# A change to a kernel

A Trainium2 kernel in raw Bass. Each change is traced through the code before it is run; then its result is given, and at the end why.

## The inputs

From the reference program:

~~~python
kernel_name = 'mk_adaln_d1_jaxref_r4_6d898b'
~~~

The reference program's inputs, by name, type and shape:

~~~text
L0_attn_x: float32 [2, 2048, 256]
L0_attn_qkv_w: float32 [768, 256]
L0_attn_qkv_b: float32 [768]
L0_attn_proj_w: float32 [256, 256]
L0_attn_proj_b: float32 [256]
L0_ffn_gate_w: float32 [8, 256]
L0_ffn_gate_b: float32 [8]
L0_ffn_expert_bias: float32 [8]
L0_ffn_w1: float32 [8, 256, 1024]
L0_ffn_b1: float32 [8, 1024]
L0_ffn_w2: float32 [8, 1024, 256]
L0_ffn_b2: float32 [8, 256]
L0_c: float32 [2, 256]
L0_wmod: float32 [256, 1536]
~~~

## The kernel

This version passes the check below. Parts that the changes do not touch are left out, as marked.

~~~python
from contextlib import ExitStack
import numpy as np
import concourse.bass as bass
from concourse import mybir
ALU = mybir.AluOpType
ACT = mybir.ActivationFunctionType
AX = mybir.AxisListType.X
F32 = mybir.dt.float32
F32R = mybir.dt.float32r
I32 = mybir.dt.int32
U32 = mybir.dt.uint32
P = 128
B, N, D = 2, 2048, 256
# ... lines 14 to 24 left out
CH = 512
CHUNKS = N // CH
STEPS = UNITS * CHUNKS
# ... lines 28 to 31 left out
AHEAD = 2
class Ctx:
    pass
def open_sem(ctx, nc, stage):
    return lambda name: ctx.enter_context(nc.semaphore(f"{stage}_{name}"))
def open_mem(ctx, nc, stage):
    sb = lambda name, shape, dt=F32: ctx.enter_context(nc.sbuf_tensor(f"{stage}_{name}", shape, dt))
    ps = lambda name, shape, dt=F32: ctx.enter_context(nc.psum_tensor(f"{stage}_{name}", shape, dt))
    return sb, ps
def setup(nc, g):
    with ExitStack() as ctx:
        sem = open_sem(ctx, nc, "set")
        sb, ps = open_mem(ctx, nc, "set")
# ... lines 45 to 50 left out
        psm = [ps(f"psm{b}", [P, 6 * D]) for b in range(B)]
# ... lines 52 to 73 left out
        def _(act):
            act.wait_ge(s_c, 16)
            nc.scalar.activation(cs[:, 0, :], cT[:].rearrange("p k b -> p (k b)"), ACT.Exp, scale=-1.0).then_inc(s_exp, 1)
# ... lines 77 to 144 left out
def qkv_stage(nc, g):
    with ExitStack() as ctx:
        sem = open_sem(ctx, nc, "qkv")
        sb, ps = open_mem(ctx, nc, "qkv")
# ... lines 149 to 159 left out
        hi = [sb(f"hi{i}", [P, 4, CH], F32R) for i in range(2)]
        lo = [sb(f"lo{i}", [P, 4, CH], F32R) for i in range(2)]
        pst = [ps(f"pst{i}", [P, KD, P]) for i in range(2)]
        psq = [ps(f"psq{i}", [P, 1024]) for i in range(2)]
        psr = [ps(f"psr{i}", [P, 4, P]) for i in range(2)]
# ... lines 165 to 170 left out
        def _(sp):
# ... lines 172 to 186 left out
            with sp.Fori(0, B) as b:
                with sp.Fori(0, 2) as half:
                    m = 2 * b + half
                    for c in range(2):
                        sp.wait_ge(s_lo, GROUP * m + 4 * c + 4 + AHEAD)
                        sp.sem_inc(s_tick_sp)
                        cols = bass.ds(half * 2 * CH + c * CH, CH)
# ... lines 194 to 256 left out
        def _(dve):
            dve.wait_ge(s_par, 48)
            dve.sem_inc(s_lo, AHEAD)
# ... lines 260 to 272 left out
                        if r >= 2:
                            dve.wait_ge(s_rw, t - 1)
                        nc.vector.tensor_add(qk[:, r % 2, :], psq[r % 2][:, 0:2 * D], qb[:, 0:2 * D]).then_inc(s_qb, 1)
                        v = g.V[:].rearrange("p (b h) t e -> p b h t e", b=B)
                        nc.vector.tensor_add(
                            v[:, bass.ds(b, 1), :, bass.ds(8 * half + r, 1), :].rearrange("p o h u e -> p (o h u) e"),
                            psq[r % 2][:, 2 * D:3 * D].rearrange("p (h e) -> p h e", h=PAIRS),
                            qb[:, 2 * D:3 * D].rearrange("p (h e) -> p h e", h=PAIRS)).then_inc(s_vb, 1)
                    def rotate(r):
                        t = GROUP * m + r
                        src = qk[:, r % 2, :].rearrange("p (h e) -> p h e", h=2 * H)
                        dve.wait_ge(s_qb, t + 1)
                        nc.vector.tensor_mul(rc[:, r % 2, :].rearrange("p (h e) -> p h e", h=2 * H), src,
                                             tab[:, 0, bass.ds(8 * half + r, 1), :].to_broadcast([P, 2 * H, HD])).then_inc(s_rc, 1)
                        dve.wait_ge(s_rc, t + 1)
                        dve.wait_ge(s_rw, t + 1)
                        if r >= 2:
                            dve.wait_ge(s_rt, t - 1)
                        nc.vector.tensor_add(rq[:, r % 2, :], rc[:, r % 2, :], rw[:, r % 2, :]).then_inc(s_rq, 1)
                    def low_part(r):
                        t = GROUP * m + r
                        c, o = r // 4, (r % 4) * P
                        dve.wait_ge(s_hi, t + 1)
                        if r % 4 == 0:
                            dve.wait_ge(s_put[c], 64 * m + 16)
                        for q, scale in ((0, SCALE), (1, 1.0)):
                            last = nc.vector.scalar_tensor_tensor(
                                lo[c][:, 2 * q:2 * q + 2, o:o + P], psr[r % 2][:, 2 * q:2 * q + 2, :], scale,
                                hi[c][:, 2 * q:2 * q + 2, o:o + P].bitcast(F32), ALU.mult, ALU.subtract)
                        last.then_inc(s_lo, 1)
                    for k in range(GROUP + 2):
                        if k < GROUP:
                            normalise(k)
                        if 1 <= k <= GROUP:
                            add_bias(k - 1)
                            rotate(k - 1)
                        if k >= 2:
                            low_part(k - 2)
        @block.tensor
        def _(pe):
            pe.wait_ge(s_par, 48)
            with pe.Fori(0, T // GROUP) as m:
                def tiles_in(r):
                    t = GROUP * m + r
                    pe.wait_ge(s_hm, 2 * t + 2)
                    if r >= 2:
                        pe.wait_ge(s_hT, t - 1)
                    for k in range(KD):
                        last = nc.tensor.transpose(pst[r % 2][:, k, :], hm[:, r % 2, k * P:(k + 1) * P], g.ident[:])
                    last.then_inc(s_tr, 1)
                def project(r):
                    t = GROUP * m + r
                    pe.wait_ge(s_hT, t + 1)
                    if r >= 2:
                        pe.wait_ge(s_vb, t - 1)
                    for n0, n1 in ((0, 512), (512, QKV)):
                        for k in range(KD):
                            last = nc.tensor.matmul(psq[r % 2][:, n0:n1], hT[:, r % 2, k, :], wq[:, k, n0:n1],
                                                    start=k == 0, stop=k == KD - 1)
                    last.then_inc(s_q, 1)
                def tiles_out(r):
                    t = GROUP * m + r
                    pe.wait_ge(s_rq, t + 1)
                    pe.wait_ge(s_lo, t - 1 + AHEAD if r >= 2 else t - r + AHEAD)
                    for k in range(4):
                        last = nc.tensor.transpose(psr[r % 2][:, k, :], rq[:, r % 2, k * P:(k + 1) * P], g.ident[:])
                    last.then_inc(s_rt, 1)
                for k in range(GROUP + 2):
                    if k < GROUP:
                        tiles_in(k)
                    if 1 <= k <= GROUP:
                        project(k - 1)
                    if k >= 2:
                        tiles_out(k - 2)
def attention(nc, g):
    KT = N // P
    GROUPS = KT // 2
    EARLY = 2
    SLOTS = 8
    BODY = GROUP
# ... lines 353 to 358 stand in the diff
        sb, ps = open_mem(ctx, nc, "att")
        K = [sb(f"K{i}", [P, N], F32R) for i in range(2)]
        QM = [sb(f"QM{i}", [P, 2, CH], F32R) for i in range(2)]
        QE = [sb(f"QE{i}", [P, 2, CH], F32R) for i in range(2)]
        VU = [sb(f"VU{i}", [P, KT, 2, VW]) for i in range(2)]
        probs = sb("probs", [P, SLOTS, 2 * CH])
        mx = sb("mx", [P, 8, 4])
        m8 = sb("m8", [P, 8])
        mh = sb("mh", [P, 8], F32R)
        mt = sb("mt", [P, 4, P])
# ... lines 369 to 376 stand in the diff
        queries_in = [sem(f"queries_in{i}") for i in range(2)]
        queries_moved = sem("queries_moved")
        buffers_set = sem("buffers_set")
        sel_set = sem("sel_set")
        values_in = sem("values_in")
        max_products = sem("max_products")
        maxima = sem("maxima")
        chain = sem("chain")
        shifts_ready = sem("shifts_ready")
        shifts_turned = sem("shifts_turned")
        shifts_placed = sem("shifts_placed")
        scores = sem("scores")
        exps = sem("exps")
        pv_groups = sem("pv_groups")
        sums_out = sem("sums_out")
        gathered = sem("gathered")
        recips = sem("recips")
# ... lines 394 to 399 stand in the diff
            with eng.Fori(0, ITERS - 1) as it:
                body(it, False)
            body(ITERS - 1, True)
        @block.sync
        def _(sp):
            def hold(semaphore, value):
                sp.wait_ge(semaphore, value)
                sp.sem_inc(tick_sp)
            def rows(part, which, first, cols):
                return g.qkT[part][which, bass.ds(first, HD), cols]
            def load_keys(i, unit):
                for hh in range(2):
                    for at, part in ((0, 0), (16, 1), (34, 0)):
                        sp.dma_start(K[i][64 * hh + at:64 * hh + at + HD, :].bitcast(F32),
                                     rows(part, 1, unit * 2 * HD + HD * hh, slice(0, N))).then_inc(keys_in[i], 16)
            def load_queries(i, unit, c):
                for hh in range(2):
                    for at, part in ((0, 0), (16, 0), (34, 1)):
                        sp.dma_start(QM[i][64 * hh + at:64 * hh + at + HD, hh, :].bitcast(F32),
                                     rows(part, 0, unit * 2 * HD + HD * hh, slice(c * CH, (c + 1) * CH))
                                     ).then_inc(queries_in[i], 16)
            def move_queries(i):
                sp.dma_start(QE[i][:].bitcast(F32), QM[i][:].bitcast(F32)).then_inc(queries_moved, 16)
            hold(buffers_set, 8)
            load_keys(0, 0)
            load_queries(0, 0, 0)
            load_queries(1, 0, 1)
            load_keys(1, 1)
            hold(queries_in[0], 96)
            move_queries(0)
            hold(queries_moved, 16)
            hold(max_products, 32)
            load_queries(0, 0, 2)
            def body(it, last):
                for r in range(BODY):
                    s = BODY * it + r
                    if r % CHUNKS == 1 and not (last or r < CHUNKS):
                        hold(pv_groups, steps_done(s - 1))
                        load_keys(0, 2 * it + 2)
                    if not (last and r == BODY - 1):
                        n = (r + 1) // 2
                        hold(queries_in[(r + 1) % 2], 96 * (4 * it + n + 1))
                        hold(pv_groups, steps_done(s))
                        move_queries((r + 1) % 2)
                    if not (last and r >= BODY - 3):
                        hold(max_products, 32 * (s + 2))
                        hold(queries_moved, 16 * (s + 2))
                        n = r + 3
                        load_queries((r + 1) % 2, 2 * it + n // CHUNKS, n % CHUNKS)
                if not last:
                    hold(pv_groups, steps_done(BODY * it + BODY))
                    load_keys(1, 2 * it + 3)
            over_iterations(sp, body)
        @block.gpsimd
        def _(pool):
            for i in range(2):
                nc.gpsimd.memset(K[i][:].bitcast(F32), 1.0).then_inc(buffers_set, 1)
                nc.gpsimd.memset(QM[i][:].bitcast(F32), 0.0).then_inc(buffers_set, 1)
                nc.gpsimd.memset(VU[i][:], 0.0).then_inc(buffers_set, 1)
            nc.gpsimd.memset(mt[:], 0.0).then_inc(buffers_set, 1)
            nc.gpsimd.memset(sel[:], 0.0).then_inc(buffers_set, 1)
            pool.wait_ge(buffers_set, 8)
            for i in range(2):
                nc.gpsimd.memset(VU[i][:, :, :, HD:WIDTH], 1.0).then_inc(sel_set, 1)
            for hh in range(2):
                for par in range(2):
                    nc.gpsimd.affine_select(out=sel[:, hh, :], in_=sel[:, hh, :], compare_op=ALU.not_equal, fill=1.0,
                                            base=-32 * (2 * hh + par), pattern=[[-1, WIDTH]],
                                            channel_multiplier=1).then_inc(sel_set, 1)
                    pool.wait_ge(sel_set, 3 + 2 * hh + par)
            def load_values(i, unit):
                nc.gpsimd.tensor_copy(VU[i][:, :, :, 0:HD],
                                      g.V[:, bass.ds(unit, 1), :, :].rearrange("p o t (h e) -> p (o t) h e", h=2)
                                      ).then_inc(values_in, 1)
            load_values(0, 0)
            load_values(1, 1)
            def body(it, last):
                if last:
                    return
                for i in range(2):
                    pool.wait_ge(pv_groups, steps_done(BODY * it + CHUNKS * (i + 1)))
                    pool.sem_inc(tick)
                    load_values(i, 2 * it + 2 + i)
# ... lines 483 to 508 stand in the diff
                for qt in range(4):
# ... lines 510 to 516 stand in the diff
                for hh in range(2):
                    for par in range(2):
                        kt, quad = 2 * j + par, 2 * hh + par
                        last = nc.tensor.matmul(PV[32 * quad:32 * quad + VW, :], VU[r // CHUNKS][:, kt, hh, :],
                                                probs[:, kt % SLOTS, hh * CH:(hh + 1) * CH],
                                                start=j == 0, stop=j == GROUPS - 1, tile_position=(0, 32 * quad))
                last.then_inc(pv_groups, 1)
            def gather(s):
                pe.wait_ge(outputs, s + 1)
                pe.wait_ge(sums_out, s + 2)
                for qt in range(4):
                    last = nc.tensor.matmul(MISC[:, qt * 2 * WIDTH:(qt + 1) * 2 * WIDTH], sums[:, qt * P:(qt + 1) * P],
                                            sel[:].rearrange("p h e -> p (h e)"), start=True, stop=True)
                last.then_inc(gathered, 1)
# ... lines 531 to 570 stand in the diff
            over_iterations(pe, body)
        @block.scalar
        def _(act):
            def place_shifts(s, r):
                act.wait_ge(queries_moved, 16 * (s + 1))
                act.wait_ge(shifts_turned, s + 1)
                for hh in range(2):
                    at = slice(64 * hh + 32, 64 * hh + 34)
                    nc.scalar.copy(QE[r % 2][at, hh, :], MISC[at, :]).then_inc(shifts_placed, 1)
            act.sem_inc(exps, AHEAD)
            act.sem_inc(sums_out, 1)
            place_shifts(0, 0)
            def body(it, last):
# ... lines 584 to 596 stand in the diff
            over_iterations(act, body)
# ... lines 598 to 609 stand in the diff
                dve.wait_ge(chain, 3 * s + 1)
                nc.vector.tensor_scalar_mul(mh[:], m8[:], -1.0).then_inc(chain, 1)
                if not (isinstance(s, int) and s == 0):
                    dve.wait_ge(shifts_turned, s)
                dve.wait_ge(chain, 3 * s + 2)
                cols = mt[:].rearrange("p q (h c) -> p q h c", h=2)
                m = m8[:].rearrange("p (q h) -> p q h", h=2)
                top = mh[:].bitcast(F32).rearrange("p (q h) -> p q h", h=2)
                nc.vector.tensor_copy(cols[:, :, :, 32], top).then_inc(chain, 1)
                nc.vector.scalar_tensor_tensor(cols[:, :, :, 33], m, -1.0, top, ALU.mult, ALU.subtract
                                               ).then_inc(shifts_ready, 1)
            def normalise(s, it, r):
                dve.wait_ge(gathered, s + 2)
                src = MISC[:, 0:8 * WIDTH].rearrange("p (q h e) -> p q h e", q=4, h=2)
                nc.vector.reciprocal(rden[:], src[:, :, :, HD]).then_inc(recips, 1)
                dve.wait_ge(recips, s + 1)
                u = 2 * it + r // CHUNKS
                t0 = 4 * (r % CHUNKS)
                for hh in range(2):
                    last = nc.vector.tensor_mul(
                        g.O[:, bass.ds(u, 1), t0:t0 + 4, hh * HD:(hh + 1) * HD].rearrange("p o t e -> p (o t) e"),
                        src[:, :, hh, 0:HD], rden[:, :, hh:hh + 1].to_broadcast([P, 4, HD]))
                last.then_inc(outputs, 1)
            dve.sem_inc(maxima, AHEAD)
            dve.sem_inc(outputs, 1)
            dve.wait_ge(buffers_set, 8)
            for grp in range(GROUPS):
                max_group(0, grp)
            shifts(0)
            for grp in range(EARLY):
                max_group(1, grp)
            def body(it, last):
                for r in range(BODY):
                    s = BODY * it + r
                    final = last and r == BODY - 1
                    for j in range(GROUPS):
                        if j < GROUPS - EARLY:
                            if not final:
                                max_group(s + 1, j + EARLY)
                                if j == GROUPS - EARLY - 1:
                                    shifts(s + 1)
                        elif not (last and r >= BODY - 2):
                            max_group(s + 2, j - GROUPS + EARLY)
                        if j == 3 and r > 0:
                            normalise(s - 1, it, r - 1)
                normalise(s, it, r)
            over_iterations(dve, body)
def projection(nc, g):
    with ExitStack() as ctx:
        sem = open_sem(ctx, nc, "proj")
        sb, ps = open_mem(ctx, nc, "proj")
        wp = sb("wp", [P, KD, D])
        pb = sb("pb", [P, D])
        oc = sb("oc", [P, 2, D])
        oT = sb("oT", [P, 2, KD, P])
        y = sb("y", [P, 2, D])
        yg = sb("yg", [P, 2, D])
        st = sb("st2", [P, T, 6])
        pst = [ps(f"pst{i}", [P, KD, P]) for i in range(2)]
        psy = [ps(f"psy{i}", [P, CH]) for i in range(2)]
        (s_par, s_oc, s_tr, s_oT, s_prod, s_y, s_yg, s_x, s_st, s_tick) = [
            sem(n) for n in "s_par s_oc s_tr s_oT s_prod s_y s_yg s_x s_st s_tick".split()]
        block = ctx.enter_context(nc.Block())
        @block.sync
        def _(sp):
            sp.dma_start(wp[:], g.wpT.rearrange("(k p) n -> p k n", p=P)).then_inc(s_par, 16)
            sp.dma_start(pb[:], g.proj_b.partition_broadcast(P)).then_inc(s_par, 16)
            sp.wait_ge(s_par, 32)
        @block.gpsimd
        def _(pool):
            with pool.Fori(0, B) as b:
                with pool.Fori(0, 2) as half:
                    m = 2 * b + half
                    def pick(r):
                        t = GROUP * m + r
                        if r >= 2:
                            pool.wait_ge(s_tr, t - 1)
                            pool.sem_inc(s_tick)
                        src = g.O[:].rearrange("p (b h) t e -> p b h t e", b=B)
                        nc.gpsimd.tensor_copy(
# ... lines 690 to 776 left out
def gate_stage(nc, g):
    with ExitStack() as ctx:
        sem = open_sem(ctx, nc, "gate")
        sb, ps = open_mem(ctx, nc, "gate")
# ... lines 781 to 786 left out
        pst = [ps(f"pst{i}", [P, KD, P]) for i in range(2)]
        psg = [ps(f"psg{i}", [P, CH]) for i in range(2)]
# ... lines 789 to 873 left out
def routing(nc, g):
    KS = B * N // FT
    with ExitStack() as ctx:
        sem = open_sem(ctx, nc, "route")
        sb, ps = open_mem(ctx, nc, "route")
# ... lines 879 to 895 left out
        psr = ps("psr", [P, CH])
        psc = ps("psc", [P, CH])
# ... lines 898 to 924 left out
        def _(dve):
# ... lines 926 to 933 left out
            then(nc.vector.reduce_max(best[:], g.logits[:], AX))
            then(nc.vector.tensor_tensor(eq[:], g.logits[:], over_e(best[:]), ALU.is_equal))
            then(nc.vector.tensor_tensor(eq[:], eq[:], over_t(rev), ALU.mult))
            then(nc.vector.reduce_max(best[:], eq[:], AX))
# ... lines 938 to 946 left out
            then(nc.vector.reduce_sum(tiles[:], more[:], AX))
# ... lines 948 to 954 left out
            then(nc.vector.reduce_sum(slotf[:], place[:], AX))
# ... lines 956 to 958 left out
            then(nc.vector.reduce_sum(which[:], past[:], AX))
            then(nc.vector.tensor_scalar_min(which[:], which[:], float(E - 1)))
            nc.vector.tensor_copy(g.which[:], which[:]).then_inc(s_v, 1)
def experts(nc, g):
    SUB = FT // P
    with ExitStack() as ctx:
        sem = open_sem(ctx, nc, "ffn")
        sb, ps = open_mem(ctx, nc, "ffn")
# ... lines 967 to 974 left out
        pst = [ps(f"pst{i}", [P, KD, FT]) for i in range(2)]
        psh = [ps(f"psh{i}", [P, 2, FT]) for i in range(4)]
        psy = [ps(f"psy{i}", [P, SUB, D]) for i in range(2)]
# ... lines 978 to 1012 left out
        def _(act):
            act.sem_inc(hid_ready, AHEAD * KF)
            def copy_turned(k, par, i):
                act.wait_ge(turned, k + 1 + AHEAD)
                nc.scalar.copy(hT[par][:], pst[par][:]).then_inc(hT_ready, 1)
            def store(k, par):
                act.wait_ge(y_ready, k + 1 + AHEAD)
# ... lines 1020 to 1039 left out
        def _(dve):
            dve.sem_inc(y_ready, AHEAD)
# ... lines 1042 to 1049 left out
        def _(pe):
            pe.sem_inc(turned, AHEAD)
# ... lines 1052 to 1060 left out
            def tile(k, par, i, last):
# ... lines 1062 to 1073 left out
                for s in range(SUB):
                    for f in range(KF):
                        if s == 0:
                            pe.wait_ge(hid_ready, KF * k + f + 1 + AHEAD * KF)
# ... lines 1078 to 1081 left out
def combine(nc, g):
    FLIGHT = 8
    with ExitStack() as ctx:
        sem = open_sem(ctx, nc, "comb")
        sb, ps = open_mem(ctx, nc, "comb")
# ... lines 1087 to 1204 left out
~~~

## The check

Each version is built for the chip and then run in the instruction-level simulator with its race detector on. The run must end, and the outputs must be finite and agree with the reference within bounds. A version can fail by a data race, a semaphore race, a deadlock, NaN or inf, wrong values, a read of memory that it has not written, or a refusal by the build. The simulator fills memory that was never written with NaN and refuses most reads of bytes that still belong to an earlier tile.

## Change 1, to the kernel above

~~~diff
--- before.py
+++ after.py
@@ -353,6 +353,8 @@
     ITERS = STEPS // BODY
     VW = 32
     WIDTH = HD + 1
+    BANKS = 3
+    EACH = 2 * KT
     USED = 64 + ROWS
     with ExitStack() as ctx:
         sem = open_sem(ctx, nc, "att")
@@ -369,8 +371,8 @@
         sums = sb("sums", [P, CH])
         sel = sb("sel", [P, 2, WIDTH])
         rden = sb("rden", [P, 4, 2])
-        PS = [ps(f"PS{i}", [P, 2 * CH]) for i in range(2)]
-        PM = [ps(f"PM{i}", [P, CH]) for i in range(2)]
+        PS = [ps(f"PS{i}", [P, CH]) for i in range(BANKS)]
+        PM = [ps(f"PM{i}", [P, CH]) for i in range(BANKS)]
         PV = ps("PV", [P, CH])
         MISC = ps("MISC", [P, CH])
         keys_in = [sem(f"keys_in{i}") for i in range(2)]
@@ -394,6 +396,8 @@
         outputs = sem("outputs")
         tick, tick_sp = sem("tick"), sem("tick_sp")
         block = ctx.enter_context(nc.Block())
+        def last_user(n, i):
+            return n - (BANKS if i >= BANKS - 1 else BANKS - 1) + 1
         def steps_done(n):
             return GROUPS * n + SLOTS // 2
         def over_iterations(eng, body):
@@ -483,26 +487,21 @@
             over_iterations(pool, body)
         @block.tensor
         def _(pe):
-            def score_products(s, r, kt):
-                pe.wait_ge(exps, KT * s + kt + 1)
-                for hh in range(2):
-                    last = nc.tensor.matmul(PS[kt % 2][:, hh * CH:(hh + 1) * CH],
-                                            K[r % BODY // CHUNKS][0:USED, kt * P:(kt + 1) * P], QE[r % 2][0:USED, hh, :],
-                                            start=True, stop=True)
-                last.then_inc(scores, 1)
-            def max_group(s, r, it, grp, h):
-                qt, i = grp // 2, (r % BODY) // CHUNKS
-                if grp == 0 and h == 0:
+            def score_product(s, r, i):
+                kt, hh = i // 2, i % 2
+                pe.wait_ge(exps, last_user(EACH * s + i, i) + AHEAD)
+                nc.tensor.matmul(PS[i % BANKS][:], K[r % BODY // CHUNKS][0:USED, kt * P:(kt + 1) * P],
+                                 QE[r % 2][0:USED, hh, :], start=True, stop=True).then_inc(scores, 1)
+            def max_product(s, r, it, i):
+                qt, kc, hh, u = i // 8, i // 2 % 4, i % 2, (r % BODY) // CHUNKS
+                if i == 0:
                     pe.wait_ge(queries_in[r % 2], 96 * (4 * it + r // 2 + 1))
                     if r % CHUNKS == 0:
-                        pe.wait_ge(keys_in[i], 96 * (it + r // BODY + 1))
-                kc = 2 * (grp % 2) + h
-                for hh in range(2):
-                    n = 32 * s + 8 * qt + 2 * kc + hh
-                    pe.wait_ge(maxima, n + 1)
-                    nc.tensor.matmul(PM[hh][:], QM[r % 2][0:USED, hh, qt * P:(qt + 1) * P],
-                                     K[i][0:USED, kc * CH:(kc + 1) * CH], start=True, stop=True
-                                     ).then_inc(max_products, 1)
+                        pe.wait_ge(keys_in[u], 96 * (it + r // BODY + 1))
+                pe.wait_ge(maxima, last_user(EACH * s + i, i) + AHEAD)
+                nc.tensor.matmul(PM[i % BANKS][:], QM[r % 2][0:USED, hh, qt * P:(qt + 1) * P],
+                                 K[u][0:USED, kc * CH:(kc + 1) * CH], start=True, stop=True
+                                 ).then_inc(max_products, 1)
             def turn_shifts(s):
                 pe.wait_ge(shifts_ready, s + 1)
                 pe.wait_ge(outputs, s if not isinstance(s, int) else max(s, 1))
@@ -510,7 +509,7 @@
                     last = nc.tensor.transpose(MISC[:, qt * P:(qt + 1) * P], mt[:, qt, :], g.ident[:])
                 last.then_inc(shifts_turned, 1)
             def value_products(s, r, it, j):
-                pe.wait_ge(exps, KT * s + 2 * j + 2 + AHEAD)
+                pe.wait_ge(exps, EACH * s + 4 * j + 4 + AHEAD)
                 if j == 0:
                     pe.wait_ge(sums_out, s + 1)
                     pe.wait_ge(values_in, 2 * it + r // CHUNKS + 1)
@@ -531,40 +530,39 @@
             pe.sem_inc(pv_groups, SLOTS // 2)
             pe.sem_inc(gathered, 1)
             pe.wait_ge(sel_set, 6)
-            for grp in range(2 * GROUPS):
-                max_group(0, 0, 0, grp // 2, grp % 2)
+            for i in range(EACH):
+                max_product(0, 0, 0, i)
             turn_shifts(0)
-            for grp in range(2 * EARLY):
-                max_group(1, 1, 0, grp // 2, grp % 2)
+            for i in range(4 * EARLY):
+                max_product(1, 1, 0, i)
             pe.wait_ge(shifts_placed, 2)
-            for kt in range(2):
-                score_products(0, 0, kt)
+            for i in range(4):
+                score_product(0, 0, i)
             def body(it, last):
                 for r in range(BODY):
                     s = BODY * it + r
                     final = last and r == BODY - 1
                     for j in range(GROUPS):
-                        def maxima_half(h):
+                        if j == GROUPS - 1 and not final:
+                            pe.wait_ge(shifts_placed, 2 * s + 4)
+                        for h in range(4):
                             if j < GROUPS - EARLY:
                                 if not final:
-                                    max_group(s + 1, r + 1, it, j + EARLY, h)
+                                    max_product(s + 1, r + 1, it, 4 * (j + EARLY) + h)
                             elif not (last and r >= BODY - 2):
-                                max_group(s + 2, r + 2, it, j - GROUPS + EARLY, h)
-                        maxima_half(0)
-                        if j == GROUPS - 1 and not final:
-                            pe.wait_ge(shifts_placed, 2 * s + 4)
-                        for h in range(2):
+                                max_product(s + 2, r + 2, it, 4 * (j - GROUPS + EARLY) + h)
                             if j < GROUPS - 1:
-                                score_products(s, r, 2 * j + 2 + h)
-                            elif not final:
-                                score_products(s + 1, r + 1, h)
-                        maxima_half(1)
+                                score_product(s, r, 4 * (j + 1) + h)
+                            elif not final and h < BANKS:
+                                score_product(s + 1, r + 1, h)
                         if j == 2 and r > 0:
                             pe.wait_ge(shifts_placed, 2 * s + 2)
                             gather(s - 1)
                         if j == GROUPS - 2 and not final:
                             turn_shifts(s + 1)
                         value_products(s, r, it, j)
+                    if not final:
+                        score_product(s + 1, r + 1, BANKS)
                 if not final:
                     pe.wait_ge(shifts_placed, 2 * s + 4)
                 gather(s)
@@ -584,13 +582,15 @@
                 for r in range(BODY):
                     s = BODY * it + r
                     for kt in range(KT):
-                        n = KT * s + kt
-                        if kt == KT - 2 and not (last and r == BODY - 1):
+                        if kt == KT - 1 and not (last and r == BODY - 1):
                             place_shifts(s + 1, r + 1)
                         if kt % 2 == 0:
                             act.wait_ge(pv_groups, (KT // 2) * s + kt // 2 + 1)
-                        act.wait_ge(scores, n + 1)
-                        nc.scalar.activation(probs[:, kt % SLOTS, :], PS[kt % 2][:], ACT.Exp).then_inc(exps, 1)
+                        for hh in range(2):
+                            i = 2 * kt + hh
+                            act.wait_ge(scores, EACH * s + i + 1)
+                            nc.scalar.activation(probs[:, kt % SLOTS, hh * CH:(hh + 1) * CH], PS[i % BANKS][:], ACT.Exp
+                                                 ).then_inc(exps, 1)
                     act.wait_ge(pv_groups, steps_done(s + 1))
                     act.wait_ge(gathered, s + 1)
                     nc.scalar.copy(sums[:], PV[:]).then_inc(sums_out, 1)
@@ -598,12 +598,10 @@
         @block.vector
         def _(dve):
             def max_group(s, grp):
-                qt = grp // 2
-                for kc in range(2 * (grp % 2), 2 * (grp % 2) + 2):
-                    for hh in range(2):
-                        n = 32 * s + 8 * qt + 2 * kc + hh
-                        dve.wait_ge(max_products, n + 1)
-                        nc.vector.reduce_max(mx[:, 2 * qt + hh, kc:kc + 1], PM[hh][:], AX).then_inc(maxima, 1)
+                for i in range(4 * grp, 4 * grp + 4):
+                    qt, kc, hh = i // 8, i // 2 % 4, i % 2
+                    dve.wait_ge(max_products, EACH * s + i + 1)
+                    nc.vector.reduce_max(mx[:, 2 * qt + hh, kc:kc + 1], PM[i % BANKS][:], AX).then_inc(maxima, 1)
             def shifts(s):
                 dve.wait_ge(maxima, 32 * s + 32 + AHEAD)
                 nc.vector.reduce_max(m8[:], mx[:], AX).then_inc(chain, 1)
~~~

### Trace

1. Hunks in order.
 - Constants: `BANKS = 3` and `EACH = 2 * KT` are added (KT = 2048/128 = 16, so EACH = 32).
 - PSUM: `PS` goes from two [P, 1024] tensors to three [P, 512]; `PM` from two [P, 512] to three.
 - `last_user(n, i)` is new and gives semaphore targets on `exps` and `maxima`.
 - PE: `score_product` and `max_product` work per matmul, on banks `i % BANKS`, with `scores`, `exps`, `max_products`, `maxima`.
 - `value_products`: new target on `exps`.
 - PE prologue and body: new interleaving, an earlier `shifts_placed` wait, and one score product after the j loop.
 - ACT: exponent per half, and `place_shifts` moves from kt = 14 to kt = 15.
 - DVE: `max_group` uses `PM[i % BANKS]`.

2. PSUM space. A [P, 512] fp32 tensor is 2048 bytes per partition, one bank. The new total is 3 + 3 + PV + MISC = 8 banks; the old was 4 + 2 + 1 + 1 = 8. The Trainium skill (PSUM page) gives 8 banks of 2 KiB and limits a matmul output to one bank. Every product writes exactly 512 columns of one tensor, so this fits with nothing spare and is legal.

3. Index maps. `kt, hh = i // 2, i % 2` gives kt 0..15 for i 0..31. On the max side `qt, kc, hh = i // 8, i // 2 % 4, i % 2` reproduces the old `8 * qt + 2 * kc + hh`. DVE's `max_group` uses the same formula over `range(4 * grp, 4 * grp + 4)`; grp 7 covers 28..31. PE calls `4 * (j + EARLY) + h` for j 0..5, giving 8..31, and 0..7 of the next step for j = 6, 7. The prologue supplies `4 * EARLY` = 8. Every product is issued once, in increasing order.

4. Does `last_user` name the right bank user when 32 is not a multiple of 3? In one step i = 30 is on bank 0, i = 31 on bank 1 and i = 29 on bank 2. At the next step:
 - i = 0 (n = 32) follows item 30 on bank 0. The function gives 32 − 2 + 1 = 31 completions, so items 0..30. Exact.
 - i = 1 (n = 33) follows item 31. It gives 32 completions. Exact.
 - i = 2 (n = 34) follows item 29. The branch `i >= BANKS - 1` gives 34 − 3 + 1 = 32, stronger than needed.
 - i = 3 (n = 35) follows item 32: 33 completions. Exact, as for all later i.

 The first targets plus AHEAD = 2 are 1, 2, 2, 3, and `act.sem_inc(exps, AHEAD)` satisfies the first three. The same holds on `maxima`, seeded by DVE. Each write to a PS or PM bank therefore follows the completed read of its previous tenant.

5. Do readers wait for the right product? Each matmul has `.then_inc(scores, 1)`, and ACT waits `EACH * s + i + 1`. DVE waits `EACH * s + i + 1` on `max_products`. The skill's tensor page says matmuls complete in program order, so the count identifies the item. PE writing one bank while ACT or DVE reads another is not a collision; same-bank access is ordered by step 4. The read/write pairing closes.

6. `probs`. The exponent writes `hh * CH:(hh + 1) * CH` of slot `kt % SLOTS`. The value product for group j reads kt 2j and 2j+1, items 4j..4j+3, and waits `EACH * s + 4 * j + 4 + AHEAD`: exactly those, after the seed. For reuse, ACT waits `pv_groups` at 8s + j + 1; the seed is SLOTS // 2 = 4, so groups through global index 8s + j − 4 are finished. Eight slots hold four groups, so the previous reader is done before either half is written.

7. Prologue by hand. Thirty-two max products of step 0 run with DVE three behind; `turn_shifts(0)` needs `shifts(0)`, which DVE performs after group 7. Eight products of step 1 follow. PE waits `shifts_placed` ≥ 2, met by `place_shifts(0, 0)`. Scores 0, 1, 2 pass on the seed. Score 3 needs `exps` ≥ 3, the exponent of item 0; ACT reaches it since `pv_groups` is seeded at 4 and `scores` is 1. No stall.

8. Middle trip, j = 2: scores 12..15 need exponents through item 12. Item 12 belongs to pair 3, whose `pv_groups` target needs only groups through 8s − 1, all finished. `gather(s - 1)` then needs the sums copy of step s − 1 and the normalise of step s − 2. DVE's `normalise(s - 1)` comes at its j = 3, after max group 5, which PE issues only after this gather. PE's later max products are thus not needed by the gather, and no cycle forms.

9. Can PE and ACT meet at `place_shifts`? At j = 6, score 31 waits for exponent 28, which is kt = 14, half 0. ACT does kt = 14 before the new condition `kt == KT - 1`, so exponent 28 needs only score 28 and `pv_groups` 8s + 8, that is group 8s + 3, already issued. PE then runs `turn_shifts(s + 1)`, and value group 6 needs exponents through item 27. At j = 7 PE waits `shifts_placed` ≥ 2s + 4. ACT, after exponent 29, waits `shifts_turned` s + 2 and the query move. Placing at kt = 14 would have blocked exponent 28 before the turn; the move to 15 resolves that.

10. The query move behind it: SP holds `steps_done(s)` = 8s + 4, meaning steps through s − 1 are finished, which PE has reached. The move target QE[(s+1)%2] was last read by scores of step s − 1, the last being item 31 at j = 6, ahead of its value group 7. The new late score `score_product(s + 1, r + 1, BANKS)` reads the other QE parity than the next move overwrites, and that move waits only on step s. Closed.

11. Step boundary. At j = 7, scores 0, 1, 2 of step s + 1 need exponents through 30, 31, 31 of step s; scores 30 and 31 were issued at j = 6. Value group 7 needs exponent 31. Only then does PE issue score 3, which needs exponent 0 of step s + 1. ACT first waits `steps_done(s + 1)` (group 7 just issued) and `gathered` ≥ s + 1, the gather of s − 1 at j = 2 or, for r = 0, the end-of-body gather. It copies sums and goes on to exponent 0. Score 3 precedes the end-of-body `gather(s)`, but ACT does not need that gather until the end of s + 1. No cycle. The next step starts at score 4.

12. At r = 7 the late score uses `K[8 % 8 // 4]` = K[0] and QE[0]. K[0]'s new keys were awaited by the max products of r + 2 = 8 issued at r = 6. `load_keys(1, ...)` after the body touches K[1], whose scores ended before value group 7. Likewise at r = 3 the late score uses K[1], while the K[0] load at r = 5 waits through step r = 3. These reads are ordered.

13. MISC: `turn_shifts(s + 1)` waits `outputs` s + 1, the normalise of s − 1. `gather(s)` follows `shifts_placed` 2s + 4. Moving the placement later leaves both waits sufficient.

14. Last trip: `final` suppresses the next-step max products, scores 0..2, score 3 and the `shifts_placed` wait. DVE has matching conditions: r = 6 skips j ≥ 6, and r = 7 skips all groups. Counts agree and every wait has its increments.

15. No fault found. The riskiest access is the late score 3 into PS[0] across the step edge; it is closed by `pe.wait_ge(exps, last_user(EACH * s + i, i) + AHEAD)` together with its place after `value_products(s, r, it, j)`. The forecast is a pass.

Verdict before the run: it passes the check (chance of passing: 93 in 100).

### Result

The version passed the check.

## Why change 1 passed

A near version deadlocked:

~~~text
DeadlockException: Deadlock detected!
simulate(): machine quiescent with 10 timeline(s) still parked — deadlock:
  Core 0: PE waits for ACT, ACT waits for PE.
  The program has branches, so an instruction said to be still to come may never run.
  Core 0: PE is stuck at I-2278 (Matmult, kernel.py:493): att_exps (Sem146) is 30 and must be >= 31. ACT I-5594 (Activation, kernel.py:590) adds 1 on each pass of its loop, and ACT is stuck in that loop at I-5727; 511 more instructions would add to it.
[cut]
~~~

From that version to this one:

~~~diff
--- before.py
+++ after.py
@@ -554,5 +554,5 @@
                             if j < GROUPS - 1:
                                 score_product(s, r, 4 * (j + 1) + h)
-                            elif not final:
+                            elif not final and h < BANKS:
                                 score_product(s + 1, r + 1, h)
                         if j == 2 and r > 0:
@@ -562,4 +562,6 @@
                             turn_shifts(s + 1)
                         value_products(s, r, it, j)
+                    if not final:
+                        score_product(s + 1, r + 1, BANKS)
                 if not final:
                     pe.wait_ge(shifts_placed, 2 * s + 4)
@@ -581,5 +583,5 @@
                     s = BODY * it + r
                     for kt in range(KT):
-                        if kt == KT - 2 and not (last and r == BODY - 1):
+                        if kt == KT - 1 and not (last and r == BODY - 1):
                             place_shifts(s + 1, r + 1)
                         if kt % 2 == 0:
~~~

The tightest place is the step edge, where PE and ACT each need work that the other does later. `score_product` issues item 31 at j = 6, before `turn_shifts(s + 1)`. Its target on `exps` in step 0 is 31 − 3 + 1 + 2 = 31, so item 28's exponent must be done.

In the near version ACT entered `place_shifts` at `kt == KT - 2`, ahead of items 28 and 29. With items 0 to 27 done and the seed of 2, `exps` is 30. That matches the message: 30, must be at least 31, PE and ACT waiting for each other. ACT was very likely held on `shifts_turned`, since PE had not reached the turn; the cut message does not print that wait. With `kt == KT - 1` items 28 and 29 come first, score 31 passes and the turn follows.

The other changed lines break a second cycle, not run alone. Score 3 of the next step needs that step's exponent 0. ACT reaches it only after `act.wait_ge(pv_groups, steps_done(s + 1))`, which needs value group 7. `h < BANKS` and the late `score_product(s + 1, r + 1, BANKS)` put score 3 after that group. The deciding rule comes from the code: an engine must not wait on a count whose increment depends on its own later instruction.

On a chip. No chip run of this version is shown, and a pass in the simulator leaves that open.

The trace in hindsight. The forecast was right. Step 9 decided it: it found that placing at kt = 14 "would have blocked exponent 28 before the turn", which is the near version's deadlock, and step 11 closed the second cycle over score 3. Recounted: `last_user` gives 31, 32, 32 and 33 completions for n = 32 to 35; score 31 needs 29; value group 6 needs 28; `steps_done(s)` is 8s + 4, seed included. No step rested on a guess. The pass agrees with the traced bank reuse at the step wrap, where 32 is not a multiple of 3.

To carry over. When score banks are split and products interleaved more finely, recompute for each product at a step edge which exponent frees its bank. Then check that ACT reaches that exponent without needing a shift turn or value group that PE issues later.
